# A change to a kernel

A Trainium2 kernel in raw Bass. Each change is traced through the code before it is run; then its result is given, and at the end why.

## The inputs

From the reference program:

~~~python
kernel_name = 'mk_conv_seq_d1_conv_nchw256_a8ae09'
_drawn_inputs = setup_inputs
def setup_inputs(seed: int = 0):
    np.random.seed(seed)
    _w = jnp.asarray
    def _rec_inputs():
        import jax
        import jax.numpy as jnp
        _gk = jax.random.key(seed)
        x = -0.000125 + 0.9999 * jax.random.normal(jax.random.fold_in(_gk, 1), (8, 256, 128, 128), jnp.float32)
        return x
    x = _rec_inputs()
    def _L0_conv_setup():
        import jax, jax.numpy as jnp
        import numpy as np
        M = 7
        EPS = 1e-08
        def _aniso_kernels(params):
            theta = jnp.arctan2(params[:, 0], params[:, 1]) / 2.0 + jnp.pi / 2.0
            lam1 = jnp.exp(params[:, 2])
            lam2 = 1.0 / (lam1 + EPS)
            lin = jnp.linspace(-(M // 2), M // 2, M, dtype=params.dtype)
            yy, xx = jnp.meshgrid(lin, lin, indexing='ij')
            cos_t = jnp.cos(theta)[:, None, None]
            sin_t = jnp.sin(theta)[:, None, None]
            x_rot = xx * cos_t + yy * sin_t
            y_rot = -xx * sin_t + yy * cos_t
            k = jnp.exp(-(x_rot ** 2 / (2.0 * lam1[:, None, None] ** 2) + y_rot ** 2 / (2.0 * lam2[:, None, None] ** 2)))
            return k / (k.sum(axis=(1, 2), keepdims=True) + EPS)
        key = jax.random.key(seed)
        ks = jax.random.split(key, 6)
        B, C, H, W = (8, 256, 128, 128)
        return {'x': jax.random.normal(ks[0], (B, C, H, W), dtype=jnp.float32), 'w1': jax.random.normal(ks[1], (M * M, 32), dtype=jnp.float32) * 0.1, 'b1': jnp.zeros((32,), dtype=jnp.float32), 'w2': jax.random.normal(ks[2], (32, 3), dtype=jnp.float32) * 0.1, 'b2': jnp.zeros((3,), dtype=jnp.float32), 'wr': jax.random.normal(ks[3], (256, 256), dtype=jnp.float32) * (1.0 / 16.0)}
    _L0_conv_all = _L0_conv_setup()
    _L0_conv_in = {k: v for k, v in _L0_conv_all.items() if k in ('w1', 'b1', 'w2', 'b2', 'wr', )}
    del _L0_conv_all
    return {
        "x": x,
        "L0_conv_w1": _L0_conv_in["w1"],
        "L0_conv_b1": _L0_conv_in["b1"],
        "L0_conv_w2": _L0_conv_in["w2"],
        "L0_conv_b2": _L0_conv_in["b2"],
        "L0_conv_wr": _L0_conv_in["wr"],
    }
def setup_inputs(seed=0):
    import zlib
    import numpy as np
    out = dict(_drawn_inputs(seed))
    spreads = {'L0_conv_b1': (0.0, 0.324), 'L0_conv_b2': (0.0, 0.1)}
    factors = {'L0_conv_w1': 4.141}
    for name, (base, spread) in spreads.items():
        noise = np.random.default_rng([zlib.crc32(name.encode()), seed]).standard_normal(out[name].shape)
        drawn = base * np.exp(spread * noise) if base else spread * noise
        out[name] = jnp.asarray(drawn.astype(out[name].dtype))
    for name, factor in factors.items():
        out[name] = (out[name] * factor).astype(out[name].dtype)
    return out
~~~

## The kernel

This version passes the check below. Parts that the changes do not touch are left out, as marked.

~~~python
from contextlib import ExitStack
import numpy as np
import concourse.bass as bass
from concourse import mybir
F32 = mybir.dt.float32
ALU = mybir.AluOpType
ACT = mybir.ActivationFunctionType
AX = mybir.AxisListType
P = 128
NB, C, H, W = 8, 256, 128, 128
KS = 7
R = 3
EPS = 1e-8
TH = 2.0 * np.pi / 128
CH = C // P
NR = 7
FG = C // 32
ROWS = 4
TILES = H // ROWS
UNITS = TILES // 2
TOTAL = NB * TILES
SLOTS = 4 * UNITS
XS = 3
ZS = 5
RS = 16
CN = 32
OG = 16
GI = C // OG
CENTRE_PAIRS = 25
GLAG = 2
EARLY = 4
FRONT_PLACE = [[0, 1, 2, 3, 4, 5, 0, 1], [4, 5, 0, 1, 4, 5, 0, 1]]
def front_place(b, g):
    return FRONT_PLACE[b][g] if b < 2 else g % 2
def front_loads(b, g):
    return 1 + sum(front_place(bb, gg) == front_place(b, g) for bb in range(b + 1) for gg in range(FG)
                   if (bb, gg) < (b, g))
def place_before(b, g):
    k = b * FG + g
    for i in range(k - 1, -1, -1):
        if front_place(*divmod(i, FG)) == front_place(b, g):
            return divmod(i, FG)
TERMS = [(0, 1, 0, 1, 1), (0, -1, 1, 1, 2), (0, 1, 0, 2, 3), (0, -1, 1, 2, 4), (0, 1, 0, 3, 5), (0, -1, 1, 3, 6),
         (1, 1, 0, 1, 0), (1, 2, 0, 2, 1), (1, -2, 1, 2, 2), (1, 2, 0, 3, 3), (1, -2, 1, 3, 4),
# ... lines 45 to 48 left out
SCALES = [-1, 1, -2, 2]
def term_rounds():
    rounds, left = [], list(TERMS)
    while left:
        seen, now = set(), []
        for t in list(left):
            if t[0] not in seen:
                seen.add(t[0])
                now.append(t)
                left.remove(t)
        rounds.append(now)
    return rounds
ROUNDS = term_rounds()
AT_SPEC, AT_FREQ, AT_HID, AT_PAR, AT_EPS, AT_EPST, AT_TAB, AT_WKN, AT_KN, AT_KAP = 3, 4, 9, 12, 19, 20, 24, 28, 29, 32
AT_BT = {0: 0, 5: 1, 8: 2, 11: 3}
AT_BM = {1: 0, 6: 1, 10: 2, 14: 3}
AT_INIT = {34: 0, 38: 1, 42: 2, 46: 3}
AT_RAW = {15: 0, 23: 1, 27: 2, 35: 3, 39: 4, 47: 5, 55: 6, 59: 7}
AT_TURN = {17: 0, 26: 1, 30: 2, 36: 3, 40: 4, 48: 5, 56: 6, 60: 7}
LOAD_SLOTS = [0, 2, 4, 6, 8, 10, 12, 14, 16, 18, 20, 22, 24, 25, 26, 28, 29, 30, 31, 33, 36, 38, 40, 42, 43, 44, 46, 48,
              49, 50, 52, 53]
AT_LOAD = {s: divmod(i, 4) for i, s in enumerate(LOAD_SLOTS)}
TERM_SLOTS = [25, 26, 27, 27, 27, 28, 29, 30, 31, 31, 31, 32, 33, 35, 35, 35, 36, 37, 39, 39, 39, 40, 41, 43]
AT_ROUND = {s: [i for i, at in enumerate(TERM_SLOTS) if at == s] for s in TERM_SLOTS}
FLAT = [t for now in ROUNDS for t in now]
AT_PAD = {47: 0, 49: 1, 52: 2, 56: 3}
AT_GT = {49: 0, 50: 1, 53: 2, 57: 3}
AT_TOTAL, AT_MAG, AT_CENTRE, AT_RAD, AT_HALF, AT_LAM, AT_EXPO, AT_EXP, AT_NORM, AT_CMAP = 5, 6, 7, 15, 16, 18, 19, 21, 22, 23
FIRST_RAW = {8: 0, 11: 1, 14: 2, 17: 3, 20: 4, 22: 5, 25: 6, 30: 7}
FIRST_TURN = {12: 0, 14: 1, 17: 2, 20: 3, 22: 4, 24: 5, 27: 6, 33: 7}
FIRST_MIX = {13: 0, 16: 1, 19: 2, 21: 3}
def a_order():
    items = []
    for p in range(-1, NB - 1):
        q, f = p + 1, p + 2
        for s in range(SLOTS):
            for at, name in ((AT_SPEC, "spec"), (AT_FREQ, "freq"), (AT_HID, "hid"), (AT_PAR, "par"), (AT_EPS, "eps"),
                             (AT_EPST, "epst"), (AT_TAB, "tab"), (AT_WKN, "wkn"), (AT_KN, "kn"), (AT_KAP, "kap")):
                if s == at:
                    items.append((name, q, 0))
            for at, name in ((AT_BT, "bt"), (AT_BM, "bm"), (AT_INIT, "init"), (AT_GT, "gt")):
                if s in at:
                    items.append((name, q, at[s]))
            for at, name in ((AT_RAW, "raw"), (AT_TURN, "turn")):
                if s in at and 2 <= f < NB:
                    items.append((name, f, at[s]))
    return {item: i for i, item in enumerate(items)}
def waves(sign):
    n = np.arange(P)
    s = np.where(n % 2 == 1, float(sign), 1.0)
    cols = [s]
    for q in range(1, R + 1):
        cols += [s * np.cos(TH * q * n), s * np.sin(TH * q * n)]
    return np.stack(cols, 1)
def wrapped():
    v = np.zeros((KS, NR, NR), complex)
    def wave(q, s):
        u = np.zeros(NR, complex)
        if q == 0:
            u[0] = 1
        else:
            u[2 * abs(q) - 1] = 1
            u[2 * abs(q)] = s * 1j * np.sign(q)
        return u
    for j in range(-R, R + 1):
        for q in range(-R, R + 1):
            src = q + j
            if -R <= src <= R and ((j > 0 and q < 0 <= src) or (j < 0 and q >= 0 > src)):
                v[j + R] += np.outer(wave(q, 1), wave(src, -1)) / P
    return v
CORNER_PAIRS = [(a, b) for a in range(R + 1, KS) for b in range(KS)]
GAMMA_ORDER = np.arange(C).reshape(4, 4, 4, 4).transpose(0, 2, 1, 3).reshape(C)
def tables():
# ... lines 122 to 158 left out
    for a, (ca, sa) in enumerate(zip(cosines, sines)):
# ... lines 160 to 162 left out
        freq[place(sa, 0) + (im + 6 + 7 * a,)] = 1
        for b, (cb, sb) in enumerate(zip(cosines, sines)):
            for side, at in ((1, 7 + 7 * a + b), (-1, 5 + 7 * a - b)):
                freq[place(ca, cb) + (at,)] += 1
                freq[place(sa, sb) + (at,)] -= side
                freq[place(ca, sb) + (im + at,)] += 1
                freq[place(sa, cb) + (im + at,)] += side
    f32 = lambda a: np.ascontiguousarray(a.astype(np.float32))
    return {
        "proj": f32(proj), "waves_m": f32(waves_m), "gather": f32(gather), "freq": f32(freq), "trig": f32(trig),
        "grid": f32(np.stack([xx, yy], 1)), "corner": f32(corner), "ident": f32(np.eye(P)),
        "fold": f32(fold), "spread_m": f32(spread_m),
        "expand": f32(expand.reshape(P, P)),
        "comb": f32(comb.reshape(P, H // CN, CN * 4)),
    }
def build(nc, xn_d, xc_d, xm_d, w1a, w1b, b1, w2, b2, wrt, wrg, tab, out):
    with ExitStack() as ctx:
        def sb(name, shape, dt=F32):
            return ctx.enter_context(nc.sbuf_tensor(name, shape, dt))
        def sem(name):
            return ctx.enter_context(nc.semaphore(name))
        res = sb("res", [P, RS, ROWS, C])
        zs = sb("zs", [P, ZS, ROWS, C])
        xc = sb("xc", [P, XS, CH, ROWS * P])
        xn = sb("xn", [P, 2, 4, 8, P])
        turned = sb("turned", [P, GI, P])
        gd = sb("gd", [P, NR, C])
        bmix = sb("bmix", [P, 8 * C])
        beta = sb("beta", [P, 2 * NR, C])
        raw = sb("raw", [P, 512])
        kn8 = sb("kn8", [P, 2, H, 8])
        dsb = sb("dsb", [P, 2, 512])
# ... lines 195 to 208 left out
        wrg_sb = sb("wrg_sb", [P, CH, C])
# ... lines 210 to 230 left out
        corner_terms = gd[0:49, :, :].rearrange("p r o -> p (r o)")[:, 0:len(CORNER_PAIRS) * 49]\
            .rearrange("p (i f) -> p i f", f=49)
        places = [xn[:, 0, :, :, :], xn[:, 1, :, :, :]]
        places += [res[:, 4 * k:4 * k + 4, :, :].rearrange("p t n o -> p t (n o)").rearrange("p t (c m) -> p t c m", m=P)
                   for k in range(4)]
        ps = ctx.enter_context(nc.psum_tensor("ps", [P, 8, 512], F32))
        A = 7
        D = 6
        first_in = sem("first_in")
        const_in = sem("const_in")
        const_set = sem("const_set")
        xn_in = [sem(f"xn_in{i}") for i in range(6)]
        pre_mm, pre_sb, pre_turn, pre_beta = sem("pre_mm"), sem("pre_sb"), sem("pre_turn"), sem("pre_beta")
        xc_in = [sem(f"xc_in{i}") for i in range(XS)]
        xm_in = [sem(f"xm_in{i}") for i in range(RS)]
        stored = [sem(f"stored{i}") for i in range(RS)]
        a_mm, a_read = sem("a_mm"), sem("a_read")
        z_mm, z_sb = sem("z_mm"), sem("z_sb")
        d_mm, d_sb = sem("d_mm"), sem("d_sb")
        q_mm, y_set = sem("q_mm"), sem("y_set")
        gam_mm, gam_add = sem("gam_mm"), sem("gam_add")
        r_add = sem("r_add")
        sq_set, power_set, mag_set, cen_set = sem("sq_set"), sem("power_set"), sem("mag_set"), sem("cen_set")
        hid_set = sem("hid_set")
        rsq_set, rad_set, hsq_set = sem("rsq_set"), sem("rad_set"), sem("hsq_set")
        half_set, lam_set = sem("half_set"), sem("lam_set")
        expo_set, exp_set, kern_set = sem("expo_set"), sem("exp_set"), sem("kern_set")
        tab_set, cmap_set = sem("tab_set"), sem("cmap_set")
        gamma_done, pad_set = sem("gamma_done"), sem("pad_set")
        dve_step = sem("dve_step")
        first_consts = [(proj, tab["proj"]), (ident, tab["ident"])]
        consts = [(waves_m, tab["waves_m"]), (gather, tab["gather"]), (freq, tab["freq"]), (trig, tab["trig"]), (grid, tab["grid"]),
                  (corner, tab["corner"]), (fold, tab["fold"]),
                  (spread_m, tab["spread_m"]), (expand, tab["expand"]), (comb, tab["comb"]),
                  (wrt_sb, wrt), (wrg_sb, wrg), (w1a_sb, w1a), (w1b_sb, w1b), (b1_sb, b1), (w2_sb, w2), (b2_sb, b2)]
        CONST_READY = 16 * len(consts)
        MEMSETS = 5
        at_a = a_order()
        def front_used(engine, b, g):
            if b < 2:
                engine.wait_ge(pre_mm, b * FG + g + 1)
            else:
                engine.wait_ge(a_mm, at_a["raw", b, g] + 1)
        def gam_before(u):
            return min(4 * (u + GLAG), GI * 4 * NB)
        block_ctx = ctx.enter_context(nc.Block())
        @block_ctx.sync
        def _(sp):
            def load_piece(b, g, i):
                if i == 0 and place_before(b, g):
                    front_used(sp, *place_before(b, g))
                at, c = front_place(b, g), 32 * g + 8 * i
                sp.dma_start(places[at][:, i, :, :], xn_d[b, :, c:c + 8, :]).then_inc(xn_in[at], 16)
            def load_front(b, g):
                for i in range(4):
                    load_piece(b, g, i)
            def load_mix(t):
                if t >= XS:
                    sp.wait_ge(z_mm, 2 * (t - XS) + 2)
                sp.dma_start(xc[:, t % XS, :, :], xc_d[t // TILES, t % TILES]).then_inc(xc_in[t % XS], 16)
            def load_res(t):
                if t >= RS:
                    sp.wait_ge(stored[t % RS], 16 * (t // RS))
                elif t % 4 == 0:
                    front_used(sp, *[divmod(k, FG) for k in range(2 * FG)
                                     if front_place(*divmod(k, FG)) == 2 + t // 4][-1])
                n = ROWS * (t % TILES)
                sp.dma_start(res[:, t % RS, :, :], xm_d[t // TILES, :, n:n + ROWS, :]).then_inc(xm_in[t % RS], 16)
            for dst, src in first_consts:
                sp.dma_start(dst[:], src).then_inc(first_in, 16)
# ... lines 301 to 324 left out
        def _(pool):
            for t in range(TOTAL):
                pool.wait_ge(y_set, 4 * (t + 1))
                pool.wait_ge(gam_add, GI * (t // 8 + 1))
                v = res[:, t % RS, :, :]
                nc.gpsimd.tensor_tensor(v, v, zs[:, t % ZS, :, :], ALU.add).then_inc(r_add, 1)
                pool.wait_ge(r_add, t + 1)
                n = ROWS * (t % TILES)
                pool.dma_start(out[t // TILES, :, n:n + ROWS, :], v).then_inc(stored[t % RS], 16)
            for s in range(RS):
                pool.wait_ge(stored[s], 16 * (TOTAL // RS))
        @block_ctx.tensor
        def _(pe):
            mm = nc.tensor.matmul
            tr = nc.tensor.transpose
            def bank_free(name, b, i=0):
                n = at_a[name, b, i]
                if n:
                    pe.wait_ge(a_read, n)
            def front_project(b, g):
                pe.wait_ge(xn_in[front_place(b, g)], 64 * front_loads(b, g))
                bank_free("raw", b, g)
                for a in range(2):
                    for j in range(4):
                        last = mm(ps[32 * j:32 * j + 32, A, :], proj[:, a, :], xn[:, g % 2, :, 2 * j + a, :],
                                  start=(a == 0), stop=(a == 1))
                last.then_inc(a_mm, 1)
            def first_project(b, g):
                k = b * FG + g
                pe.wait_ge(xn_in[front_place(b, g)], 64 * front_loads(b, g))
                if k >= 2:
                    pe.wait_ge(pre_sb, k - 1)
                for a in range(2):
                    for j in range(4):
                        last = mm(ps[32 * j:32 * j + 32, 4 + k % 2, :], proj[:, a, :],
                                  places[front_place(b, g)][:, :, 2 * j + a, :], start=(a == 0), stop=(a == 1))
                last.then_inc(pre_mm, 1)
            def first_turn(b, g):
                k = b * FG + g
                pe.wait_ge(pre_sb, k + 1)
                if k >= 2:
                    pe.wait_ge(pre_beta, k - 1)
                for i in range(4):
                    last = tr(ps[:, 2 + k % 2, P * i:P * (i + 1)], dsb[:, k % 2, P * i:P * (i + 1)], ident[:])
                last.then_inc(pre_turn, 1)
            def front_turn(b, g):
                bank_free("turn", b, g)
                for i in range(4):
                    last = tr(ps[:, A, P * i:P * (i + 1)], raw[:, P * i:P * (i + 1)], ident[:])
                last.then_inc(a_mm, 1)
            def mix(t, pair):
                if pair == 0:
                    pe.wait_ge(xc_in[t % XS], 16 * (t // XS + 1))
                if t >= 1:
                    pe.wait_ge(z_sb, 2 * t - 1 + pair)
                for i in range(2):
                    n = 2 * pair + i
                    for h in range(CH):
                        last = mm(ps[:, pair, C * i:C * (i + 1)], xc[:, t % XS, h, P * n:P * (n + 1)],
                                  wrt_sb[:, h, :], start=(h == 0), stop=(h == CH - 1))
                last.then_inc(z_mm, 1)
            def clear_delta():
                zeros = kn8[:, 0, 0:64, :].rearrange("p n s -> p (n s)")
                mm(ps[:, D, :], zeros[:, 0:P], zeros, start=True, stop=True)
            def project(u):
                b, first = divmod(8 * u, H)
                pe.wait_ge(z_sb, 4 * u + 4)
                if u >= 1:
                    pe.wait_ge(d_sb, u)
                for e in range(2):
                    for j in range(4):
                        last = mm(ps[32 * j:32 * j + 8, D, C * e:C * (e + 1)], kn8[:, b % 2, first + 4 * e + j, :],
                                  zs[:, (2 * u + e) % ZS, j, :], start=True, stop=True)
                last.then_inc(d_mm, 1)
            def spread(u):
                pe.wait_ge(d_sb, u + 1)
                pe.wait_ge(gam_add, gam_before(u + 1))
                if u >= 1:
                    pe.wait_ge(y_set, 8 * u)
                for e in range(2):
                    for j in range(4):
                        last = mm(ps[:, 2 + j, C * e:C * (e + 1)], expand[32 * j:32 * j + 8, :],
                                  dsb[32 * j:32 * j + 8, u % 2, C * e:C * (e + 1)], start=True, stop=True)
                last.then_inc(q_mm, 1)
            def gamma_spread(u):
# ... lines 410 to 413 left out
                if u >= 1:
                    pe.wait_ge(y_set, 8 * u)
                if u == -GLAG:
                    pe.wait_ge(pre_beta, 2 * FG)
                pe.wait_ge(a_read, at_a["gt", b, v] + 1)
                if gam_before(u) > 0:
                    pe.wait_ge(gam_add, gam_before(u))
                for i in range(4):
                    for j in range(4):
                        rows = slice(32 * j, 32 * j + 32)
                        tile = ps[:, 2 + j, :].rearrange("p (n o) -> p n o", o=OG)
                        last = mm(tile[:, :, 4 * i:4 * i + 4], turned[rows, 4 * v + i, :], comb[rows, ci, :],
                                  start=True, stop=True)
                last.then_inc(gam_mm, 1)
            def slot(p, s):
                q, f = p + 1, p + 2
                if q < NB:
                    chain(q, s)
                if f == 1:
                    if s in FIRST_RAW:
                        first_project(f, FIRST_RAW[s])
                    if s in FIRST_TURN:
                        first_turn(f, FIRST_TURN[s])
                    if s in FIRST_MIX:
                        mix(FIRST_MIX[s], 0)
                        mix(FIRST_MIX[s], 1)
                elif f < NB:
                    if s in AT_RAW:
                        front_project(f, AT_RAW[s])
                    if s in AT_TURN:
                        front_turn(f, AT_TURN[s])
            def chain(q, s):
                if s == AT_SPEC:
                    bank_free("spec", q)
                    for j in range(4):
                        last = mm(ps[32 * j:32 * j + 32, A, :], waves_m[:, 0, :],
                                  beta[:, 2 * j:2 * j + 2, :].rearrange("p r o -> p (r o)"), start=True, stop=True)
                    last.then_inc(a_mm, 1)
                if s == AT_FREQ:
                    bank_free("freq", q)
                    for r in range(2):
                        last = mm(ps[0:32 + CENTRE_PAIRS, A, 0:C], freq[:, r, :], raw[:, C * r:C * (r + 1)],
                                  start=(r == 0), stop=(r == 1))
                    last.then_inc(a_mm, 1)
                if s in AT_BT:
                    i = AT_BT[s]
                    bank_free("bt", q, i)
                    for r in range(2 * i, min(2 * i + 2, NR)):
                        for h in range(CH):
                            at = P * (2 * (r % 2) + h)
                            last = tr(ps[:, A, at:at + P], beta[:, NR + r, P * h:P * (h + 1)], ident[:])
                    last.then_inc(a_mm, 1)
                if s in AT_BM:
                    i = AT_BM[s]
                    bank_free("bm", q, i)
                    for r in range(2 * i, min(2 * i + 2, NR)):
                        for h in range(CH):
                            at = P * (2 * (r % 2) + h)
                            last = mm(ps[:, A, C * (r % 2):C * (r % 2 + 1)], raw[:, at:at + P], wrg_sb[:, h, :],
                                      start=(h == 0), stop=(h == CH - 1))
                    last.then_inc(a_mm, 1)
                if s == AT_HID:
                    bank_free("hid", q)
                    pe.wait_ge(cen_set, q + 1)
                    mm(ps[0:32, A, 0:1], w1a_sb[:], cen[:], start=True, stop=False)
                    mm(ps[0:32, A, 0:1], w1b_sb[:], cen[0:CENTRE_PAIRS - 1, :],
                       start=False, stop=True).then_inc(a_mm, 1)
                if s == AT_PAR:
                    bank_free("par", q)
                    pe.wait_ge(hid_set, q + 1)
                    mm(ps[:, A, 0:3], hid_rep[:], w2_sb[:], start=True, stop=False)
                    mm(ps[:, A, 0:3], ones[0:1, :], b2_sb[:], start=False, stop=True).then_inc(a_mm, 1)
                if s == AT_EPS:
                    bank_free("eps", q)
                    for j in range(4):
                        last = mm(ps[32 * j:32 * j + 32, A, :], waves_m[:, 1, :], bmix[:, 512 * j:512 * j + 512],
                                  start=True, stop=True)
                    last.then_inc(a_mm, 1)
                if s == AT_EPST:
                    bank_free("epst", q)
                    for r in range(2):
                        last = mm(ps[0:49, A, 0:C], gather[:, r, :], raw[:, C * r:C * (r + 1)],
                                  start=(r == 0), stop=(r == 1))
                    last.then_inc(a_mm, 1)
                if s == AT_TAB:
                    bank_free("tab", q)
                    pe.wait_ge(kern_set, q + 1)
                    for t in range(2):
                        mm(ps[:, A, 8 * t:8 * t + 7], trig[:, t, :], kern[0:KS, 56:63], start=True, stop=True)
                        mm(ps[0:KS, A, P * (1 + t):P * (2 + t)], kern[0:KS, 56:63], trig[:, t, :], start=True, stop=True)
                        last = mm(ps[32 * t:32 * t + KS, A, 384:512], kern[0:KS, 49:56], trig[:, t, :],
                                  start=True, stop=True)
                    last.then_inc(a_mm, 1)
                if s == AT_WKN:
                    bank_free("wkn", q)
                    pe.wait_ge(tab_set, q + 1)
                    for t in range(2):
                        mm(ps[:, A, 0:H], ptab[:, t, :], trig[:, t, :], start=(t == 0), stop=(t == 1))
                    for r in range(3):
                        last = mm(ps[:, A, H * (1 + r):H * (2 + r)], fold[:, r, :], ks2[:], start=True, stop=True)
                    last.then_inc(a_mm, 1)
                if s == AT_KN:
                    bank_free("kn", q)
                    for r in range(3, NR):
                        last = mm(ps[:, A, H * (r - 3):H * (r - 2)], fold[:, r, :], ks2[:], start=True, stop=True)
                    last.then_inc(a_mm, 1)
                if s == AT_KAP:
                    bank_free("kap", q)
                    pe.wait_ge(cmap_set, q + 1)
                    mm(ps[0:49, A, 0:C], cmap[:], eps_t[:], start=True, stop=True).then_inc(a_mm, 1)
                if s in AT_INIT:
                    i = AT_INIT[s]
                    bank_free("init", q, i)
                    for r in range(2 * i, min(2 * i + 2, NR)):
                        last = mm(ps[:, A, C * (r % 2):C * (r % 2 + 1)], spread_m[:, r, :], kap[:], start=True, stop=True)
                    last.then_inc(a_mm, 1)
                if s in AT_GT:
                    v = AT_GT[s]
                    bank_free("gt", q, v)
                    pe.wait_ge(pad_set, 4 * q + v + 1)
                    for i in range(4):
                        idx = 4 * v + i
                        src = padded[:, OG * idx:OG * (idx + 1), :].rearrange("p o r -> p (o r)")
                        last = tr(ps[:, A, P * i:P * (i + 1)], src, ident[:])
                    last.then_inc(a_mm, 1)
            pe.wait_ge(first_in, 16 * len(first_consts))
            for g in range(FG):
                first_project(0, g)
                if g >= 1:
                    first_turn(0, g - 1)
            first_turn(0, FG - 1)
            pe.wait_ge(pre_beta, FG)
            pe.wait_ge(const_in, CONST_READY)
            pe.wait_ge(const_set, MEMSETS)
            clear_delta()
            for u in range(-UNITS, NB * UNITS):
                p, s = u // UNITS, 4 * (u % UNITS)
                if 2 * u >= EARLY:
# ... lines 552 to 560 left out
                slot(p, s + 2)
                if 2 * u >= EARLY:
                    mix(2 * u + 1, 1)
                if u >= -GLAG:
                    gamma_spread(u)
                slot(p, s + 3)
                if u >= 0:
                    project(u)
            spread(NB * UNITS - 1)
        @block_ctx.scalar
        def _(act):
            def copy(o, i):
                return nc.scalar.activation(o, i, ACT.Copy)
            def bank_full(name, b, i=0):
                act.wait_ge(a_mm, at_a[name, b, i] + 1)
            def front_raw(b, g):
                bank_full("raw", b, g)
                copy(raw[:], ps[:, A, :]).then_inc(a_read, 1)
            def front_turned(b, g):
                bank_full("turn", b, g)
                copy(beta[:, :, 32 * g:32 * (g + 1)],
                     ps[:, A, :].rearrange("p (c r) -> p r c", r=16)[:, 0:2 * NR, :]).then_inc(a_read, 1)
            def first_raw(b, g):
                k = b * FG + g
                act.wait_ge(pre_mm, k + 1)
                if k >= 2:
                    act.wait_ge(pre_turn, k - 1)
                copy(dsb[:, k % 2, :], ps[:, 4 + k % 2, :]).then_inc(pre_sb, 1)
            def first_turned(b, g):
                k = b * FG + g
                act.wait_ge(pre_turn, k + 1)
                copy(beta[:, :, 32 * g:32 * (g + 1)],
                     ps[:, 2 + k % 2, :].rearrange("p (c r) -> p r c", r=16)[:, 0:2 * NR, :]).then_inc(pre_beta, 1)
            def z_rows(t, pair):
                act.wait_ge(z_mm, 2 * t + pair + 1)
                if t >= ZS:
                    act.wait_ge(r_add, t - ZS + 1)
                copy(zs[:, t % ZS, 2 * pair:2 * pair + 2, :], ps[:, pair, :].rearrange("p (n o) -> p n o", n=2))\
                    .then_inc(z_sb, 1)
            def delta_rows(u):
                act.wait_ge(d_mm, u + 1)
                if u >= 2:
                    act.wait_ge(q_mm, u - 1)
                copy(dsb[:, u % 2, :], ps[:, D, :]).then_inc(d_sb, 1)
            def chain(q, s):
                if s in AT_BT:
                    i = AT_BT[s]
                    width = 512 if i < 3 else 256
                    bank_full("bt", q, i)
                    copy(raw[:, 0:width], ps[:, A, 0:width]).then_inc(a_read, 1)
                if s in AT_BM:
                    i = AT_BM[s]
                    width = 512 if i < 3 else 256
                    bank_full("bm", q, i)
                    copy(bmix[:, 512 * i:512 * i + width], ps[:, A, 0:width]).then_inc(a_read, 1)
                if s == AT_SPEC:
                    bank_full("spec", q)
                    copy(raw[:], ps[:, A, :]).then_inc(a_read, 1)
                if s == AT_FREQ:
                    bank_full("freq", q)
                    nc.scalar.activation(power[:], ps[0:32 + CENTRE_PAIRS, A, 0:C], ACT.Square).then_inc(a_read, 1)
                if s == AT_MAG:
                    act.wait_ge(power_set, q + 1)
                    nc.scalar.activation(power[0:CENTRE_PAIRS, :], power[0:CENTRE_PAIRS, :], ACT.Sqrt,
                                         scale=(1.0 / (P * C)) ** 2).then_inc(mag_set, 1)
                if s == AT_RAD:
                    act.wait_ge(rsq_set, q + 1)
                    nc.scalar.activation(pc[:, 14:15], pc[:, 13:14], ACT.Sqrt).then_inc(rad_set, 1)
                if s == AT_LAM:
                    act.wait_ge(hsq_set, q + 1)
                    nc.scalar.activation(pc[:, 20:21], pc[:, 19:20], ACT.Sqrt).then_inc(half_set, 1)
                    nc.scalar.activation(pc[:, 27:28], pc[:, 2:3], ACT.Exp).then_inc(lam_set, 1)
                if s == AT_EXP:
                    act.wait_ge(expo_set, q + 1)
                    nc.scalar.activation(g4[:], g3[:], ACT.Exp, scale=-1.0).then_inc(exp_set, 1)
                if s == AT_EPS:
                    bank_full("eps", q)
                    copy(raw[:], ps[:, A, :]).then_inc(a_read, 1)
                if s == AT_EPST:
                    bank_full("epst", q)
                    copy(eps_t[:], ps[0:49, A, 0:C]).then_inc(a_read, 1)
                if s == AT_WKN:
                    bank_full("wkn", q)
                    copy(wt[:, q % 2, :], ps[:, A, 0:H])
                    copy(kn8[:, q % 2, :, 0:3].rearrange("p n r -> p r n"),
                         ps[:, A, H:4 * H].rearrange("p (r n) -> p r n", r=3)).then_inc(a_read, 1)
                if s == AT_KN:
                    bank_full("kn", q)
                    copy(kn8[:, q % 2, :, 3:7].rearrange("p n r -> p r n"),
                         ps[:, A, :].rearrange("p (r n) -> p r n", r=4)).then_inc(a_read, 1)
                if s == AT_KAP:
                    bank_full("kap", q)
                    copy(kap[0:49, :], ps[0:49, A, 0:C]).then_inc(a_read, 1)
                if s in AT_PAD:
                    v = AT_PAD[s]
                    act.wait_ge(gamma_done, q + 1)
                    copy(padded[:, 64 * v:64 * v + 64, 0:NR].rearrange("p o r -> p r o"),
                         gd[:, :, 64 * v:64 * v + 64]).then_inc(pad_set, 1)
                if s in AT_GT:
                    v = AT_GT[s]
                    bank_full("gt", q, v)
                    copy(turned[:, 4 * v:4 * v + 4, :], ps[:, A, :].rearrange("p (i m) -> p i m", m=P))\
                        .then_inc(a_read, 1)
            def slot(p, s):
                q, f = p + 1, p + 2
                if q < NB:
                    chain(q, s)
                if f == 1:
                    if s in FIRST_RAW:
                        first_raw(f, FIRST_RAW[s])
                    if s in FIRST_TURN:
                        first_turned(f, FIRST_TURN[s])
                    if s in FIRST_MIX:
                        z_rows(FIRST_MIX[s], 0)
                        z_rows(FIRST_MIX[s], 1)
                elif f < NB:
                    if s in AT_RAW:
                        front_raw(f, AT_RAW[s])
                    if s in AT_TURN:
                        front_turned(f, AT_TURN[s])
            for g in range(FG):
                first_raw(0, g)
                if g >= 1:
                    first_turned(0, g - 1)
            first_turned(0, FG - 1)
            for u in range(-UNITS, NB * UNITS):
                p, s = u // UNITS, 4 * (u % UNITS)
                if u >= 1:
                    delta_rows(u - 1)
                for i in range(4):
                    if 2 * u >= EARLY:
                        z_rows(2 * u + i // 2, i % 2)
                    slot(p, s + i)
            delta_rows(NB * UNITS - 1)
        @block_ctx.vector
        def _(dve):
# ... lines 697 to 699 left out
            def mark(ins):
                step[0] += 1
                ins.then_inc(dve_step, 1)
            def settle():
                dve.wait_ge(dve_step, step[0])
            def link(ins):
                mark(ins)
                settle()
# ... lines 708 to 714 left out
            def col(i, j=None):
                return pc[:, i:(i + 1 if j is None else j)]
            def bank_full(name, b, i=0):
                dve.wait_ge(a_mm, at_a[name, b, i] + 1)
            def total_power(k):
                dve.wait_ge(a_read, at_a["freq", k, 0] + 1)
                real, imag = power[0:CENTRE_PAIRS, :], power[32:32 + CENTRE_PAIRS, :]
                tt(real, real, imag, ALU.add).then_inc(power_set, 1)
            def centre(k):
                dve.wait_ge(mag_set, k + 1)
                nc.vector.tensor_reduce(cen[:], power[0:CENTRE_PAIRS, :], AX.X, ALU.add).then_inc(cen_set, 1)
            def hidden(k):
                bank_full("hid", k)
                ts(hid[:], ps[0:32, A, 0:1], b1_sb[:], 0.0, ALU.add, ALU.max).then_inc(a_read, 1)
                dve.wait_ge(a_read, at_a["hid", k, 0] + 1)
                ts(hid_rep[:], ones[:], hid[:], None, ALU.mult).then_inc(hid_set, 1)
            def direction(k):
                bank_full("par", k)
                cp(col(0, 3), ps[:, A, 0:3]).then_inc(a_read, 1)
                dve.wait_ge(a_read, at_a["par", k, 0] + 1)
                link(stt(col(3, 5), col(0, 2), -1.0, col(0, 2), ALU.mult, ALU.max))
                link(tt(col(5), col(3), col(4), ALU.max))
# ... lines 737 to 743 left out
            def half_angle(k):
                dve.wait_ge(rad_set, k + 1)
                link(nc.vector.reciprocal(col(15), col(14)))
                link(ts(col(16, 18), col(9, 11), col(15), None, ALU.mult))
                link(stt(col(18), col(17), -1.0, col(17), ALU.mult, ALU.max))
                ts(col(19), col(18), 0.5, 0.5, ALU.mult, ALU.add).then_inc(hsq_set, 1)
# ... lines 750 to 779 left out
            def normalise(k):
                dve.wait_ge(exp_set, k + 1)
                link(nc.vector.tensor_reduce(col(34), g4[:, 0:49], AX.X, ALU.add))
                link(ts(col(35), col(34), EPS, None, ALU.add))
                link(nc.vector.reciprocal(col(36), col(35)))
                ts(kern[:], g4[:], col(36), None, ALU.mult).then_inc(kern_set, 1)
            def corner_map(k):
                dve.wait_ge(kern_set, k + 1)
                if k >= 1:
                    dve.wait_ge(pad_set, 4 * k)
                first = KS * (R + 1)
                weights = kern[0:49, first:49].unsqueeze(2).broadcast_to([49, len(CORNER_PAIRS), 49])
                link(tt(corner_terms, corner[:], weights, ALU.mult))
                nc.vector.tensor_reduce(cmap[:], corner_terms.rearrange("p i f -> p f i"), AX.X, ALU.add)\
                    .then_inc(cmap_set, 1)
            def scale_tables(k):
                bank_full("tab", k)
                mark(cp(ptab[:, 0, :], ps[0:KS, A, P:2 * P]))
                mark(ts(ptab[:, 1, :], ps[0:KS, A, 2 * P:3 * P], -1.0, None, ALU.mult))
                for t in range(2):
                    mark(cp(ks2[32 * t:32 * t + KS, :], ps[32 * t:32 * t + KS, A, 384:512]))
                src = ps[:, A, 0:16].rearrange("p (t d) -> p t d", t=2)[:, :, 4:7]
                for i, s in enumerate(SCALES):
                    mark(ts(kn[:, i, :].rearrange("p (t d) -> p t d", t=2), src, s / P, None, ALU.mult))
                settle()
                dve.sem_inc(tab_set, 1)
                dve.sem_inc(a_read, 1)
            def gamma(k, s, terms):
                settle()
                added = [i for at, i in AT_INIT.items() if at < s]
                if added:
                    dve.wait_ge(a_read, at_a["init", k, added[-1]] + 1)
                dve.wait_ge(cmap_set, k + 1)
                for i in terms:
# ... lines 814 to 819 left out
            def corner_part(k, i):
                rows = slice(2 * i, min(2 * i + 2, NR))
                bank_full("init", k, i)
                settle()
                tt(gd[:, rows, :], gd[:, rows, :],
                   ps[:, A, 0:C * (rows.stop - rows.start)].rearrange("p (r o) -> p r o", o=C), ALU.add)\
                    .then_inc(a_read, 1)
                if i == 3:
                    dve.wait_ge(a_read, at_a["init", k, 3] + 1)
                    nc.vector.memset(padded[:, :, NR:8], 0.0).then_inc(gamma_done, 1)
            def weigh(u):
                b, first = divmod(8 * u, H)
                dve.wait_ge(q_mm, u + 1)
                if first == 0:
                    dve.wait_ge(a_read, at_a["kn", b, 0] + 1)
                for e in range(2):
                    for j in range(4):
                        n = first + 4 * e + j
                        v = zs[:, (2 * u + e) % ZS, j, :]
                        stt(v, v, wt[:, b % 2, n:n + 1], ps[:, 2 + j, C * e:C * (e + 1)],
                            ALU.mult, ALU.add).then_inc(y_set, 1)
            def gamma_add(u, i):
                chunk, v = divmod(u + GLAG, 4)
                if chunk >= NB * 4:
                    return
                if (v, i) == (0, 0):
                    for t in range(8 * chunk, 8 * chunk + 8):
                        dve.wait_ge(xm_in[t % RS], 16 * (t // RS + 1))
                dve.wait_ge(gam_mm, u + GLAG + 1)
                first, o = 8 * chunk % RS, OG * (4 * v + i)
                rows = res[:, first:first + 8, :, :].rearrange("p t n o -> p (t n) o")[:, :, o:o + OG]
                tt(rows, rows, ps[:, 2 + i, :].rearrange("p (n o) -> p n o", o=OG), ALU.add).then_inc(gam_add, 1)
# ... lines 852 to 874 left out
            def slot(p, s):
                if p + 1 < NB:
                    small(p + 1, s)
            for u in range(-UNITS, NB * UNITS):
# ... lines 879 to 887 left out
                slot(p, s + 3)
            weigh(NB * UNITS - 1)
def kernel(x, L0_conv_w1, L0_conv_b1, L0_conv_w2, L0_conv_b2, L0_conv_wr):
    import concourse.bacc as bacc
# ... lines 892 to 894 left out
    mid = 24
    wr = np.ascontiguousarray(np.asarray(L0_conv_wr).T.reshape(CH, P, C).transpose(1, 0, 2))
    tiles = x.reshape(NB, CH, P, TILES, ROWS * W)
    arrays = {
        "xn": np.ascontiguousarray(x.transpose(0, 2, 1, 3)),
        "xc": np.ascontiguousarray(tiles.transpose(0, 3, 2, 1, 4)),
        "xm": np.ascontiguousarray(x.transpose(0, 3, 2, 1)),
        "w1a": np.ascontiguousarray(np.concatenate([w1[mid + 1:], w1[mid:mid + 1]])),
        "w1b": np.ascontiguousarray(w1[mid - 1::-1]),
        "b1": np.ascontiguousarray(np.asarray(L0_conv_b1).reshape(32, 1)),
        "w2": np.ascontiguousarray(L0_conv_w2),
        "b2": np.ascontiguousarray(np.asarray(L0_conv_b2).reshape(1, 3)),
        "wrt": wr,
        "wrg": np.ascontiguousarray(wr[:, :, GAMMA_ORDER]),
    }
    arrays.update(tables())
    nc = bacc.Bacc("TRN2", target_bir_lowering=False, num_devices=1)
    aps = {n: nc.dram_tensor(f"in_{n}", a.shape, mybir.dt.from_np(a.dtype), kind="ExternalInput").ap()
           for n, a in arrays.items()}
    out = nc.dram_tensor("out", (NB, W, H, C), F32, kind="ExternalOutput").ap()
    own = {n: aps[n] for n in ("w1a", "w1b", "b1", "w2", "b2", "wrt", "wrg")}
    tab = {n: a for n, a in aps.items() if n not in own and n not in ("xn", "xc", "xm")}
    build(nc, xn_d=aps["xn"], xc_d=aps["xc"], xm_d=aps["xm"], **own, tab=tab, out=out)
    r = run_bass_kernel_spmd(nc, [{f"in_{n}": a for n, a in arrays.items()}], core_ids=[0])
    return np.ascontiguousarray(r.results[0]["out"].transpose(0, 3, 2, 1))
~~~

## The check

Each version is built for the chip and then run in the instruction-level simulator with its race detector on. The run must end, and the outputs must be finite and agree with the reference within bounds. A version can fail by a data race, a semaphore race, a deadlock, NaN or inf, wrong values, a read of memory that it has not written, or a refusal by the build. The simulator fills memory that was never written with NaN and refuses most reads of bytes that still belong to an earlier tile.

## Change 1, to the kernel above

~~~diff
--- before.py
+++ after.py
@@ -62,6 +62,9 @@
 AT_SPEC, AT_FREQ, AT_HID, AT_PAR, AT_EPS, AT_EPST, AT_TAB, AT_WKN, AT_KN, AT_KAP = 3, 4, 9, 12, 19, 20, 24, 28, 29, 32
 AT_BT = {0: 0, 5: 1, 8: 2, 11: 3}
 AT_BM = {1: 0, 6: 1, 10: 2, 14: 3}
+AT_MOVE = {s + 1: g for s, g in ((15, 0), (23, 1), (27, 2), (35, 3), (39, 4), (47, 5), (55, 6), (59, 7))}
+AT_FETCH = {39: 0, 63: 1}
+LATE_BM = {5: 0, 6: 1, 10: 2, 14: 3}
 AT_INIT = {34: 0, 38: 1, 42: 2, 46: 3}
 AT_RAW = {15: 0, 23: 1, 27: 2, 35: 3, 39: 4, 47: 5, 55: 6, 59: 7}
 AT_TURN = {17: 0, 26: 1, 30: 2, 36: 3, 40: 4, 48: 5, 56: 6, 60: 7}
@@ -86,7 +89,8 @@
                              (AT_EPST, "epst"), (AT_TAB, "tab"), (AT_WKN, "wkn"), (AT_KN, "kn"), (AT_KAP, "kap")):
                 if s == at:
                     items.append((name, q, 0))
-            for at, name in ((AT_BT, "bt"), (AT_BM, "bm"), (AT_INIT, "init"), (AT_GT, "gt")):
+            for at, name in ((AT_BT if q < 2 else {}, "bt"), (AT_BM if q < 2 else LATE_BM, "bm"), (AT_INIT, "init"),
+                             (AT_GT, "gt")):
                 if s in at:
                     items.append((name, q, at[s]))
             for at, name in ((AT_RAW, "raw"), (AT_TURN, "turn")):
@@ -175,7 +179,7 @@
         "expand": f32(expand.reshape(P, P)),
         "comb": f32(comb.reshape(P, H // CN, CN * 4)),
     }
-def build(nc, xn_d, xc_d, xm_d, w1a, w1b, b1, w2, b2, wrt, wrg, tab, out):
+def build(nc, xn_d, xc_d, xm_d, w1a, w1b, b1, w2, b2, wrt, wrg, tab, moved_d, out):
     with ExitStack() as ctx:
         def sb(name, shape, dt=F32):
             return ctx.enter_context(nc.sbuf_tensor(name, shape, dt))
@@ -257,6 +261,7 @@
         expo_set, exp_set, kern_set = sem("expo_set"), sem("exp_set"), sem("kern_set")
         tab_set, cmap_set = sem("tab_set"), sem("cmap_set")
         gamma_done, pad_set = sem("gamma_done"), sem("pad_set")
+        moved_out, moved_in = sem("moved_out"), sem("moved_in")
         dve_step = sem("dve_step")
         first_consts = [(proj, tab["proj"]), (ident, tab["ident"])]
         consts = [(waves_m, tab["waves_m"]), (gather, tab["gather"]), (freq, tab["freq"]), (trig, tab["trig"]), (grid, tab["grid"]),
@@ -445,6 +450,8 @@
             def chain(q, s):
                 if s == AT_SPEC:
                     bank_free("spec", q)
+                    if q >= 2:
+                        pe.wait_ge(moved_in, 16 * CH * (q - 1))
                     for j in range(4):
                         last = mm(ps[32 * j:32 * j + 32, A, :], waves_m[:, 0, :],
                                   beta[:, 2 * j:2 * j + 2, :].rearrange("p r o -> p (r o)"), start=True, stop=True)
@@ -455,7 +462,7 @@
                         last = mm(ps[0:32 + CENTRE_PAIRS, A, 0:C], freq[:, r, :], raw[:, C * r:C * (r + 1)],
                                   start=(r == 0), stop=(r == 1))
                     last.then_inc(a_mm, 1)
-                if s in AT_BT:
+                if s in AT_BT and q < 2:
                     i = AT_BT[s]
                     bank_free("bt", q, i)
                     for r in range(2 * i, min(2 * i + 2, NR)):
@@ -463,7 +470,7 @@
                             at = P * (2 * (r % 2) + h)
                             last = tr(ps[:, A, at:at + P], beta[:, NR + r, P * h:P * (h + 1)], ident[:])
                     last.then_inc(a_mm, 1)
-                if s in AT_BM:
+                if s in AT_BM and q < 2:
                     i = AT_BM[s]
                     bank_free("bm", q, i)
                     for r in range(2 * i, min(2 * i + 2, NR)):
@@ -471,6 +478,15 @@
                             at = P * (2 * (r % 2) + h)
                             last = mm(ps[:, A, C * (r % 2):C * (r % 2 + 1)], raw[:, at:at + P], wrg_sb[:, h, :],
                                       start=(h == 0), stop=(h == CH - 1))
+                    last.then_inc(a_mm, 1)
+                if s in LATE_BM and q >= 2:
+                    i = LATE_BM[s]
+                    bank_free("bm", q, i)
+                    pe.wait_ge(moved_in, 16 * CH * (q - 1))
+                    for r in range(2 * i, min(2 * i + 2, NR)):
+                        for h in range(CH):
+                            last = mm(ps[:, A, C * (r % 2):C * (r % 2 + 1)], beta[:, NR + r, P * h:P * (h + 1)],
+                                      wrg_sb[:, h, :], start=(h == 0), stop=(h == CH - 1))
                     last.then_inc(a_mm, 1)
                 if s == AT_HID:
                     bank_free("hid", q)
@@ -573,13 +589,29 @@
                 return nc.scalar.activation(o, i, ACT.Copy)
             def bank_full(name, b, i=0):
                 act.wait_ge(a_mm, at_a[name, b, i] + 1)
+            groups_out = [0]
+            def raw_free():
+                if groups_out[0]:
+                    act.wait_ge(moved_out, 16 * 8 * groups_out[0])
             def front_raw(b, g):
                 bank_full("raw", b, g)
+                raw_free()
                 copy(raw[:], ps[:, A, :]).then_inc(a_read, 1)
+            def front_move(b, g):
+                act.wait_ge(a_read, at_a["raw", b, g] + 1)
+                for k in range(8):
+                    first = 16 * k + NR
+                    act.dma_start(moved_d[b, g, :, k].rearrange("i r m -> r i m"),
+                                  raw[first:first + NR, :].rearrange("r (i m) -> r i m", m=P)).then_inc(moved_out, 16)
+                groups_out[0] += 1
+            def front_fetch(b, h):
+                act.wait_ge(moved_out, 16 * 8 * groups_out[0])
+                act.dma_start(beta[:, NR:2 * NR, P * h:P * (h + 1)],
+                              moved_d[b, 4 * h:4 * h + 4].rearrange("g i k r m -> (g i k) r m")).then_inc(moved_in, 16)
             def front_turned(b, g):
                 bank_full("turn", b, g)
-                copy(beta[:, :, 32 * g:32 * (g + 1)],
-                     ps[:, A, :].rearrange("p (c r) -> p r c", r=16)[:, 0:2 * NR, :]).then_inc(a_read, 1)
+                copy(beta[:, 0:NR, 32 * g:32 * (g + 1)],
+                     ps[:, A, :].rearrange("p (c r) -> p r c", r=16)[:, 0:NR, :]).then_inc(a_read, 1)
             def first_raw(b, g):
                 k = b * FG + g
                 act.wait_ge(pre_mm, k + 1)
@@ -603,18 +635,20 @@
                     act.wait_ge(q_mm, u - 1)
                 copy(dsb[:, u % 2, :], ps[:, D, :]).then_inc(d_sb, 1)
             def chain(q, s):
-                if s in AT_BT:
+                if s in AT_BT and q < 2:
                     i = AT_BT[s]
                     width = 512 if i < 3 else 256
                     bank_full("bt", q, i)
                     copy(raw[:, 0:width], ps[:, A, 0:width]).then_inc(a_read, 1)
-                if s in AT_BM:
-                    i = AT_BM[s]
+                at_bm = AT_BM if q < 2 else LATE_BM
+                if s in at_bm:
+                    i = at_bm[s]
                     width = 512 if i < 3 else 256
                     bank_full("bm", q, i)
                     copy(bmix[:, 512 * i:512 * i + width], ps[:, A, 0:width]).then_inc(a_read, 1)
                 if s == AT_SPEC:
                     bank_full("spec", q)
+                    raw_free()
                     copy(raw[:], ps[:, A, :]).then_inc(a_read, 1)
                 if s == AT_FREQ:
                     bank_full("freq", q)
@@ -635,6 +669,7 @@
                     nc.scalar.activation(g4[:], g3[:], ACT.Exp, scale=-1.0).then_inc(exp_set, 1)
                 if s == AT_EPS:
                     bank_full("eps", q)
+                    raw_free()
                     copy(raw[:], ps[:, A, :]).then_inc(a_read, 1)
                 if s == AT_EPST:
                     bank_full("epst", q)
@@ -674,10 +709,14 @@
                         z_rows(FIRST_MIX[s], 0)
                         z_rows(FIRST_MIX[s], 1)
                 elif f < NB:
+                    if s in AT_FETCH:
+                        front_fetch(f, AT_FETCH[s])
                     if s in AT_RAW:
                         front_raw(f, AT_RAW[s])
                     if s in AT_TURN:
                         front_turned(f, AT_TURN[s])
+                    if s in AT_MOVE:
+                        front_move(f, AT_MOVE[s])
             for g in range(FG):
                 first_raw(0, g)
                 if g >= 1:
@@ -911,9 +950,10 @@
     nc = bacc.Bacc("TRN2", target_bir_lowering=False, num_devices=1)
     aps = {n: nc.dram_tensor(f"in_{n}", a.shape, mybir.dt.from_np(a.dtype), kind="ExternalInput").ap()
            for n, a in arrays.items()}
+    moved = nc.dram_tensor("moved", (NB, FG, 4, 8, NR, P), F32).ap()
     out = nc.dram_tensor("out", (NB, W, H, C), F32, kind="ExternalOutput").ap()
     own = {n: aps[n] for n in ("w1a", "w1b", "b1", "w2", "b2", "wrt", "wrg")}
     tab = {n: a for n, a in aps.items() if n not in own and n not in ("xn", "xc", "xm")}
-    build(nc, xn_d=aps["xn"], xc_d=aps["xc"], xm_d=aps["xm"], **own, tab=tab, out=out)
+    build(nc, xn_d=aps["xn"], xc_d=aps["xc"], xm_d=aps["xm"], **own, tab=tab, moved_d=moved, out=out)
     r = run_bass_kernel_spmd(nc, [{f"in_{n}": a for n, a in arrays.items()}], core_ids=[0])
     return np.ascontiguousarray(r.results[0]["out"].transpose(0, 3, 2, 1))
~~~

### Trace

1. Hunks in order.
- Constants: `AT_MOVE` = slots 16, 24, 28, 36, 40, 48, 56, 60; `AT_FETCH` = 39, 63; `LATE_BM` = 5, 6, 10, 14.
- `a_order`: no "bt" items for q >= 2, and "bm" at the `LATE_BM` slots.
- `build` gains `moved_d`, plus semaphores `moved_out` and `moved_in`.
- PE: "spec" waits `moved_in` for q >= 2; bt and old bm only for q < 2; the late bm reads `beta[:, NR + r, ...]` as stationary operand, into bank 7.
- ACT: `raw_free`, `front_move` (raw to DRAM), `front_fetch` (DRAM to high rows of `beta`), `front_turned` narrowed to the low NR rows.
- ACT chain: bt for q < 2, bm by q, `raw_free` before the spec and eps copies; slot calls added.
- `kernel`: DRAM tensor "moved" of (8, 8, 4, 8, 7, 128) in F32.

2. Layout of the detour. `front_project` puts 32 rows per j into bank 7, columns being (i, m). The old copy `"p (c r) -> p r c", r=16` shows that after the transpose a column is 16 * channel + r. So raw row 16k + r, column (i, m), is channel 32g + 8i + k, projected row r, position m. `front_move` takes rows 16k + 7 to 16k + 13 (k = 7: 119 to 125, inside 128) and writes `moved_d[b, g, :, k]` viewed as r, i, m. Both sides are [7, 4, 128]. The fetch reads `moved_d[b, 4h:4h+4]` as (g i k) r m: strides 28672, 7168, 896 nest contiguously, 4 * 4 * 8 = 128 partitions. The destination is [128, 7, 128]. Partition becomes the channel within half h, in order 32g + 8i + k. It fits.

3. Does the late bm compute the same product? Formerly bt transposed `beta[:, NR + r, P * h:...]` (position on partitions, channel in columns) into raw, giving [channel, m] at `at = P * (2 * (r % 2) + h)`. Now `beta[:, NR + r, P * h:P * (h + 1)]` is directly [channel of half h, m], against the same `wrg_sb[:, h, :]`, with the same start and stop. Two r values occupy columns 0:256 and 256:512 in sequence, each group closed before the next opens. Same numbers.

4. Does anything else read the high rows in the old layout? Spec reads `beta[:, 2 * j:2 * j + 2, :]`; for j = 3 that is rows 6 and 7, and row 7 is now channel-major. Its product lands in partitions 96:128, columns 256:512, and reaches freq through `raw[:, C * r:C * (r + 1)]`. The `place` function inside `tables` is left out. The spectrum has NR = 7 rows, 0 to 6, and row 7 was already from the other projection before the change, so a zero weight there is the consistent reading. Fetched values are finite, so no NaN passes through a zero weight. Spec waits `moved_in`, so that read is also ordered.

5. a_order against the engines. For q = 2 the sequence is spec(3), freq(4), bm0(5), bm1(6), hid(9), bm2(10), par(12), bm3(14), raw0(15), turn0(17), eps(19). PE issues exactly these: `AT_BT` and `AT_BM` are guarded by q < 2 and `LATE_BM` by q >= 2. ACT takes the same items through `at_bm`, and DVE's hid and par read the new `at_a`. Each item still makes one `a_mm` and one `a_read` increment. No printed consumer asks for a missing "bt" key. Partly left-out DVE lines cannot be examined.

6. Does a raw writer overtake the outgoing DMAs? The raw writers printed are bt (q < 2), spec, eps and front_raw. bt of q = 1 is at slots 0 to 11 of p = 0, before the first move at 16. Trip f = 2, g = 0: copy at 15, move at 16 gives `moved_out` 128; eps at 19 calls `raw_free` and waits 128. g = 1: raw at 23 waits 128 again, move at 24 makes 256, raw at 27 waits 256. g = 7: move at 60 reaches 1024; spec of the next period waits 1024. Every overwrite is covered.

7. Does the move read a finished raw? The DMA must not read `raw` before the copy into it is complete, so a wait is needed here. `act.wait_ge(a_read, at_a["raw", b, g] + 1)` supplies it. Could another engine's increment meet it early? At slot 24 "tab" from DVE follows, but PE's tab first has `bank_free`, which requires the raw increment. `a_read` therefore counts in bank order. The wait is exact.

8. Shared counting of eight DMAs on `moved_out`. The skill warns that intermediate values prove nothing when several DMAs share a semaphore. Every wait here is for 128 * `groups_out`, the total issued. A new group is issued only after `raw_free` saw the prior total, so no later increment can fill in. The last total is 48 * 128 = 6144.

9. Fetch before data? Slot 39: `AT_FETCH` is tested before `AT_RAW`, with g = 0 to 3 moved at 16, 24, 28, 36, so the wait is for 512 in f = 2 and h = 0 needs exactly groups 0 to 3. Slot 63: g = 7 was moved at 60, wait 1024, and h = 1 uses groups 4 to 7. Every element of `moved_d[b]` is written before its read. The DRAM read after write is closed by the completion wait.

10. Does the fetch overwrite `beta` rows still in use? Period p = 0: q = 1 reads high rows in bt up to slot 11, and spec at 3; ACT has waited for those `a_mm` counts before slot 39, and TensorE matmuls complete in order. The earlier `first_turned` writes are ordered through `pe.wait_ge(pre_beta, 2 * FG)` in `gamma_spread` at u = -2, then PE's `a_mm`, then ACT's `bank_full`. Period p = 1: q = 2's late bm ends at 14, and ACT waited for it. Narrowed `front_turned` touches rows 0 to 6 only, so it cannot collide with the fetch.

11. `moved_in`. q = 2 waits 32, both fetches of f = 2; q = 5 waits 128, four images; q = 7 waits 192, six images f = 2 to 7. The next image's first fetch is at slot 39 after ACT observed `a_mm` for spec, hence after PE passed the wait. Neither of the two increments in flight can be mistaken.

12. Deadlock? PE at slot 3 of period p waits for the fetch at ACT's slot 63 of p - 1. ACT reaching that slot needs `z_rows` and bank items that PE issues before slot 3. The fetch needs only the move DMAs, which need raw copies already made. Nothing circles.

13. Legality. The ACT queue may issue HWDGE DMAs; source and destination dtypes match, PSUM is not touched, and partition is dim 0 of raw and of `beta`. Descriptor counts are small. The late stationary operand is 128 unit-step columns in SBUF. "moved" has no kind, which the Trainium skill does not cover; an internal scratch is the evident default.

14. Weighing. No printed line leaves an access unordered or a count short. The riskiest new access is the fetch into `beta`'s high rows, closed before it by ACT's waits on the bm items, and after it by `pe.wait_ge(moved_in, 16 * CH * (q - 1))`. The residual doubts are the freq weight of row 7 and the unprinted DVE lines. The forecast is a pass.

Verdict before the run: it passes the check (chance of passing: 86 in 100).

### Result

The version passed the check. It also gave the right result on a Trainium2 chip.

## Why change 1 passed

A near version failed with a data race:

~~~text
RaceCondition: Single-core race (core 0)
READ(beta) without proper synchronization with prior op WRITE(beta) that updates moved_in to 16, but this READ only waited on moved_in >= 0. The prior op is SDMA packets on HWDGE queue of Activation (qActDynamicHW) engines 0,1,2,3,4,5,6,7,8,9,10,11,12,13,14,15 (#32 on engine 0).
Prior Instruction I-12827 : ACT DMACopy wait:S[moved_out]>=512 out=[dt.float32@beta_set+1792:[[3584, 128], [256, 7], [1, 128]]] in=[dt.float32@moved_set+458752:[[128, 896], [1, 1], [1, 128]]] queue=qActDynamicHW mode=Copy oob_is_err=True cce_op=AluOpType.bypass single_packet=False ant_dge_precooked=False  update:S[moved_in]+=16
[cut]
~~~

From that version to this one:

~~~diff
--- before.py
+++ after.py
@@ -65,5 +65,5 @@
 AT_MOVE = {s + 1: g for s, g in ((15, 0), (23, 1), (27, 2), (35, 3), (39, 4), (47, 5), (55, 6), (59, 7))}
 AT_FETCH = {39: 0, 63: 1}
-LATE_BM = {6: 0, 9: 1, 10: 2, 14: 3}
+LATE_BM = {5: 0, 6: 1, 10: 2, 14: 3}
 AT_INIT = {34: 0, 38: 1, 42: 2, 46: 3}
 AT_RAW = {15: 0, 23: 1, 27: 2, 35: 3, 39: 4, 47: 5, 55: 6, 59: 7}
@@ -451,4 +451,6 @@
                 if s == AT_SPEC:
                     bank_free("spec", q)
+                    if q >= 2:
+                        pe.wait_ge(moved_in, 16 * CH * (q - 1))
                     for j in range(4):
                         last = mm(ps[32 * j:32 * j + 32, A, :], waves_m[:, 0, :],
~~~

The easiest place to break is `spec`, which looks like a reader of the old low rows only. For j = 3 its operand `beta[:, 2 * j:2 * j + 2, :]` takes rows 6 and 7. Row 7 is NR, the first row that `front_fetch` fills by DMA.

This version puts `pe.wait_ge(moved_in, 16 * CH * (q - 1))` before those matmuls. For q = 2 that is 32: two fetches of 16 each, so only the full total meets it.

The near version lacks those two added lines in `chain`. The diff also moves two `LATE_BM` slots, from 6 and 9 to 5 and 6, which adds no wait to `spec` and so cannot remove this race. By the code, slot 9 was a separate fault: `a_order` counts "hid" before "bm" there, while PE's `chain` issues bm first, so `bank_free` would wait for a read that PE has not yet made possible; the message does not report it, since the race at slot 3 comes earlier. Its message names a WRITE(beta) by I-12827, after `moved_out` >= 512, at offset 1792 = 7 * 256, from DRAM offset 458752, which is image 2. That is the fetch of h = 0. The READ "only waited on moved_in >= 0". The reading instruction is cut off; by elimination it is the j = 3 matmul of `spec` at slot 3, the only printed reader of the fetched rows for q >= 2 that has no `moved_in` wait in the near version, since the late bm matmuls have their own.

The deciding rule is in the Trainium skill's DMA page: the data has landed only once the full completion count has arrived. The code shows the overlap of rows. Whether the near version's values would differ was not run.

The trace in hindsight. The forecast was right. Step 4 decided it: it found that j = 3 reads rows 6 and 7 and closed that with the `moved_in` wait; step 11 counted the wait to 32, 128 and 192, which recount correctly, as do 512, 1024 and 6144.



The zero weight of row 7 in step 4 rested on the left-out part of `tables`. The unprinted DVE lines and the scratch tensor without a kind were also open; the pass shows that none of them breaks this version, without showing the weight itself.

To carry over. When a DMA replaces an engine copy as the writer of part of a buffer, check every reader whose slice crosses into that part, even by one unused row, and give the first such reader on each engine the full completion wait.
